# Normalised input feeding windowed single-KV-head attention and top-4 routed experts

A Trainium2 kernel in raw Bass, and a series of changes to it. Each change is traced through the code, then its result is given.

The kernel normalises 16 tiles of 128 tokens, projects queries, one key and value head and the router logits, and runs windowed attention beside a routed and a shared expert layer. Each engine has its own unrolled instruction list, and one loop over T carries maxima, scores, weighing and output projection for neighbouring tiles while VectorE advances the generator `routing()` a few steps at a time. PSUM is one tensor cut into eight banks: for example `bank[4]` holds transposed queries, `bank[5]` weighted values, and `bank[7]` late projections, the attention output and the expert row in turn. Counting semaphores alone order the engines; on TensorE the lists behind `small_free()` and `wide_free()` remember the last reader of a shared bank and wait for its count.

## The inputs

The reference program's inputs, by name, type and shape:

~~~text
L0_attn_x: float32 [4, 512, 256]
L0_attn_Wq: float32 [256, 256]
L0_attn_Wk: float32 [256, 16]
L0_attn_Wv: float32 [256, 16]
L0_attn_Wo: float32 [256, 256]
L0_attn_bo: float32 [256]
L0_ffn_router_w: float32 [256, 64]
L0_ffn_router_bias: float32 [64]
L0_ffn_wg: float32 [64, 256, 64]
L0_ffn_wu: float32 [64, 256, 64]
L0_ffn_wd: float32 [64, 64, 256]
L0_ffn_swg: float32 [2, 256, 256]
L0_ffn_swu: float32 [2, 256, 256]
L0_ffn_swd: float32 [2, 256, 256]
~~~

## The kernel

This version passes the check below. Parts that the changes do not touch are left out, as marked.

~~~python
import itertools
from contextlib import ExitStack
import numpy as np
import concourse.bass as bass
from concourse import mybir
B, L, D = 4, 512, 256
H, HD = 16, 16
ROT = HD // 4
WINDOW = 64
ROPE_BASE = 10000.0
MASKED = -1.0e9
E, F, TOPK = 64, 64, 4
S, HS = 2, 256
P = 128
NT = B * L // P
TPB = L // P
NC = D // P
QB = P // WINDOW
NBLK = NT * TOPK + E - 1
GS = 4
NGRP = -(-NBLK // GS)
NQK = (H + 1) * HD
NPROJ = NQK + HD + E
FC = S * HS // P
QPARTS = (0, 0, 0, 1, 1, 2)
KPARTS = (0, 1, 2, 0, 1, 0)
SROWS = len(QPARTS) * HD
MROWS = 2
QROWS = 16
EDGE = QROWS - 1
NQG = P // QROWS
NEAR = WINDOW + EDGE
KROWS = SROWS + MROWS + 2 * EDGE
GT = 4
WE = 2 * NC * F
EPS = 1e-5
LIFT = 2.0 ** 14
BEYOND, TAKEN = 3.0e38, -3.0e38
def layout_constants():
# ... lines 40 to 44 left out
    f32 = {
# ... lines 46 to 48 left out
        "ends": np.tile(P * np.arange(E), (P, 1)),
        "row": P * part[:, None],
    }
    b16 = {
# ... lines 53 to 55 left out
        "ramp": np.tile(np.arange(P), (P, 1)),
# ... lines 57 to 62 left out
    sees = np.tile(sees.reshape(2 * EDGE, 1, QROWS), (1, NQG * H, 1)).reshape(2 * EDGE, NQG * H * QROWS)
# ... lines 64 to 83 left out
SEMAPHORES = (
# ... lines 85 to 100 left out
    def __init__(self, t):
        self.t, self.o = t, 0
# ... lines 103 to 109 left out
def build(nc, x, Wq, Wk, Wv, Wo, bo, router_w, router_bias, wg, wu, wd, swg, swu, swd, c32, c16, edges, w32, w16, out):
    f32, bf16, f16 = mybir.dt.float32, mybir.dt.bfloat16, mybir.dt.float16
    i32, u32 = mybir.dt.int32, mybir.dt.uint32
    ALU, ACT, AX = mybir.AluOpType, mybir.ActivationFunctionType, mybir.AxisListType
    ctx = ExitStack()
    s = {n: ctx.enter_context(nc.semaphore("s_" + n)) for n in SEMAPHORES}
    def sb(name, shape, dt=f32):
        return ctx.enter_context(nc.sbuf_tensor(name, shape, dt))
    def in_steps(v, *dims):
        return bass.AP(v.tensor, v.offset, [list(v.ap[0])] + [list(d) for d in dims])
    psum = ctx.enter_context(nc.psum_tensor("bank", [P, 8 * 512], f32))
# ... lines 121 to 133 left out
    base_d = nc.dram_tensor("base_d", (NT, P, D), f32, kind="Internal").ap()
    xs_d = nc.dram_tensor("xs_d", (NT * P * TOPK, D), f32, kind="Internal").ap()
    y_d = nc.dram_tensor("y_d", (NBLK * P, D), f32, kind="Internal").ap()
# ... lines 137 to 151 left out
    EG = 8
    GW = EG * WE
# ... lines 154 to 159 left out
    VW = 2 * HD
# ... lines 161 to 171 left out
    SCORES_AT = ar.o // D
    NQ = 3
# ... lines 174 to 199 left out
    NX, NW = 8, 4
# ... lines 201 to 205 left out
    OTHER_DOWN = NT * TOPK // GS + 1
# ... lines 207 to 213 left out
    PICKS_AT = NT - 2
    aTb = yb[1][:, 0, :].rearrange("p (c n) -> p c n", c=NC)
    ob = [yb[1][:, 1 + i, :] for i in range(2)]
    XB = NT * TOPK
# ... lines 218 to 220 left out
    GN = GT * P
# ... lines 222 to 224 left out
    LATE_AT = af.o // D + E - 1
    acc = af.take(NT * D).rearrange("p (t d) -> p t d", t=NT)
    ACC_AT = af.o // D + E - 1
# ... lines 228 to 234 left out
    PER_T = QB * 2
    LOADS = {"wproj": 3 * 16, "wsh": 2 * S * 16, "wo": 4 * 16, "w": 2 * NC * 16, "wdn": 2 * 16}
    XT = lambda T: (T + 1) * PER_T
    last_fill = 1 + 2 + 2
    NHID = NT // GT * FC
    def shared_units():
        for i in range(NHID):
            yield "hidden", i
            if FC <= i < NHID - 2:
                yield "project", i - FC
        for T in range(NHID - 2 - FC, NT):
            yield "project", T
    gate_bank = lambda i: bank[(0, 1, 3)[i % 3]]
    up_bank = lambda i: bank[(4, 2, 7)[i % 3]]
    shared_bank = lambda T: bank[5 + T % 2][:, 0:D]
    FETCH_FIRST = 4
    SUM_FIRST = (10, 11, 12)
    FIRST = 10
    ROUTE = ((1, 1, 0, 1), (1, 1, 0, 0), (0, 0, 1, 1), (0, 0, 1, 0), (0, 0, 1, 1), (0, 0, 1, 0), (0, 0, 1, 1), (0, 0, 1, 0),
             (0, 0, 1, 1), (0, 0, 0, 1), (0, 0, 1, 1), (0, 0, 1, 1))
    route_at = lambda T: ROUTE[T] if T < len(ROUTE) else (0, 0, 0, 1)
    EXPERT_ROW, EXPONENTS, BIAS_AT = 13, 4, 18
    SCATTERED_AT = lambda T: 6 if T in (NT - 4, NT - 3) else 4
    NORM = ((0,), (1,), (2, 3))
    on_act = lambda T: T % TPB >= TPB // 2
    ready = lambda T: (s["normed_act" if on_act(T) else "normed"], T // TPB * (TPB // 2) + T % (TPB // 2) + 1)
    AHEAD = (2,)
    LATE_TILES = (((3,), (), (4, 5), (6,)), ((7,), (), (), (8,))) + tuple(((), (), (), (t,)) for t in range(9, NT))
    late_tile = lambda T, i: LATE_TILES[T][i] if T < len(LATE_TILES) else ()
    proj_bank = lambda T: bank[5 if T in (4, 6) else 7]
    KVR = P
    KV_AT = 2
    kvr_of = lambda T: psum[:, KV_AT * 512 + T * KVR:KV_AT * 512 + (T + 1) * KVR]
    kvr_of_tiles = lambda lo, hi: psum[:, KV_AT * 512 + lo * KVR:KV_AT * 512 + hi * KVR].rearrange("p (t n) -> p t n", n=KVR)
    BUSY = 18
    in_group = lambda G: range(G * GS, min((G + 1) * GS, NBLK))
    up_bank_of = lambda G: bank[1 + G % 2]
    y_banks = lambda G: ((bank[3], bank[5]), (bank[6], bank[7]))[G % 2]
    turn_bank = lambda b: bank[4 * (b % 2)]
    turned = lambda b: (s["gT_dve"] if b % 2 == 0 else s["gT_out"], b // 2 + 1)
    turns_of = lambda G: [[b for b in range(4 * G + 6 + 2 * k, 4 * G + 8 + 2 * k) if b < XB] for k in range(2)]
    stack_bank = lambda T: bank[4 if T else 7]
    def tensor(pe):
        small_reader = []
        wide_reader = []
        def wide_free():
            if wide_reader:
                sem, n = wide_reader[-1]
                pe.wait_ge(sem, n)
        def small_free():
            if small_reader:
                sem, n = small_reader[-1]
                pe.wait_ge(sem, n)
        def transpose_x(T):
# ... lines 289 to 295 left out
            pe.transpose(bank[T % 2][:, 0:P], x_n[b][:, t, 0::NC], ident)
            pe.transpose(bank[T % 2][:, P:2 * P], x_n[b][:, t, 1::NC], ident).then_inc(s["x_T"], 1)
        def keys_and_logits(T):
            if T == 0:
# ... lines 300 to 306 left out
        def kvr_read():
            pe.wait_ge(s["biased"], 2)
            pe.wait_ge(s["logit"], 2)
            pe.wait_ge(s["kv_out"], B)
        def busy():
            pe.wait_ge(s["fill"], 1)
            for _ in range(BUSY):
                pe.matmul(bank[4][0:SROWS, 0:5 * SROWS].rearrange("p (t n) -> p t n", n=SROWS), ktok[:, 0, 0:SROWS],
                          ktok[:, 0:5, 0:SROWS], start=True, stop=True)
        def project(T):
            if T == 4:
                kvr_read()
            if proj_bank(T) is bank[7]:
                wide_free()
                wide_reader.append((s["proj_q"], T + 1))
            elif T == 6:
                pe.wait_ge(s["proj_q"], 5)
            for c in range(NC):
                ins = pe.matmul(proj_bank(T)[:, 0:H * HD], xnT[:, c, T * P:(T + 1) * P], wproj[:, c, 0:H * HD],
                                start=c == 0, stop=c == NC - 1)
            ins.then_inc(s["proj"], 1)
        def stack(T, i):
            if T == 0 and i == 0:
                pe.wait_ge(s["c16"], 16)
                pe.wait_ge(s["fill"], 1 + 2)
            if i == 0:
                pe.wait_ge(s["q_left"], 2 * T + 2)
            if T == 0 and i == 0:
                wide_free()
                wide_reader.append((s["q_out"], 2))
            if T == 1 and i == 0:
                kvr_read()
            if T or i:
                pe.wait_ge(s["q_out"], 2 * T + i)
            o = stack_bank(T)[:, :].bitcast(bf16).rearrange("p (h n) -> p h n", n=P)
            for h in range(8):
                ins = pe.transpose(o[0:SROWS + MROWS, h, :], qrow[T % 2][:, 8 * i + h, :], identb)
            ins.then_inc(s["q_T"], 1)
        def stack_k(T):
            pe.wait_ge(s["k_split"], T // TPB + 1)
            small_free()
            pe.transpose(small16[0:SROWS + MROWS, 0:P], ktok[:, T, :], identb).then_inc(s["k_T"], 1)
            small_reader.append((s["k_out"], T + 1))
        def maxima(T, w):
            if w == 0:
                pe.wait_ge(s["k_near"], T + 1)
                pe.wait_ge(s["q_out"], 2 * T + 2)
            if T == 0 and w == 0:
                pe.wait_ge(s["edges"], 3 * 16)
            for e in range(2):
                n = PER_T * T + 2 * w + e
                if n >= 2:
                    pe.wait_ge(s["max"], n - 1)
                for i in range(4):
                    u, g = 4 * w + 2 * e + i // 2, i % 2
                    at = u % 4 * QROWS + 1
                    ins = pe.matmul(bank[e][:, i * NEAR:(i + 1) * NEAR],
                                    qS[0:KROWS, T % NQ, u, 8 * g:8 * g + 8, :].rearrange("p h q -> p (h q)"),
                                    kN[0:KROWS, near_of(T), u, at:at + NEAR], start=True, stop=True)
                ins.then_inc(s["by_query"], 1)
        def place(T):
            pe.wait_ge(s["mpart"], 2 * T + 2)
            small_free()
            maxima_of = negmax[T % 2].rearrange("p m n -> p (m n)")
            if T < NT - 1:
                pe.transpose(small16[0:MROWS * H, 0:P], maxima_of, identb).then_inc(s["max_T"], 1)
            else:
                for g in range(2):
                    ins = pe.transpose(small16[0:MROWS * NQG, g * P:(g + 1) * P], maxima_of[:, g::2], identb)
                ins.then_inc(s["max_T"], 1)
            small_reader.append((s["max_out"], T + 1))
        def scores(T, w, e):
            n = PER_T * T + 2 * w + e
            if w == 0 and e == 0:
                pe.wait_ge(s[f"placed{T % 2}"], (T // 2 + 1) * MROWS * 16)
            if n == 0:
                pe.wait_ge(s["rank_read"], 2)
            if n >= 2:
                pe.wait_ge(s["exp"], n - 1)
            for i in range(2):
                u = 4 * w + 2 * e + i
                ins = pe.matmul(bank[2 + e][:, i * 256:(i + 1) * 256], kN[0:KROWS, near_of(T), u, :],
                                qS[0:KROWS, T % NQ, u, :, :].rearrange("p h q -> p (h q)"), start=True, stop=True)
            ins.then_inc(s["by_key"], 1)
        def last_scores(w):
            T = NT - 1
# ... lines 393 to 399 left out
        def last_maxima(w):
# ... lines 401 to 403 left out
            for e in range(2):
# ... lines 405 to 408 left out
                ins.then_inc(s["by_key"], 1)
        def weigh(T, w):
            n = QB * T + w
            pe.wait_ge(s["exp"], 2 * n + 2)
            if w == 1:
                v = v0[:, T, :]
            else:
                v = v1[:, T, :]
                if T % TPB == 0:
                    pe.wait_ge(s[f"v1_{T // TPB}"], 32)
                if T:
                    pe.wait_ge(s["o_out"], T)
                else:
                    pe.wait_ge(s["proj_q"], 2 * TPB - 1)
                    pe.wait_ge(s["kv_out"], B)
            by_head = probs[n % 2].rearrange("p (u h q) -> p u h q", u=4, h=H)
            for j in range(4):
                ins = pe.matmul(bank[5][32 * j:32 * j + 32, w * 256:(w + 1) * 256], v,
                                by_head[:, :, 4 * j:4 * j + 4, :].rearrange("p u h q -> p u (h q)"), start=True, stop=True)
            ins.then_inc(s["weighted"], 1)
        def tokens(T):
            pe.wait_ge(s["o_out"], T + 1)
            small_free()
            for g in range(4):
                ins = pe.transpose(small_bank[:, g * P:(g + 1) * P], oT[:, g, :], ident)
            ins.then_inc(s["o_T"], 1)
            small_reader.append((s["a_tok"], T + 1))
        def attention(T):
            pe.wait_ge(s["a_tok"], T + 1)
            for c in range(NC):
                ins = pe.transpose(small_bank[:, c * P:(c + 1) * P], a_tok[:, c * P:(c + 1) * P], ident)
            ins.then_inc(s["a_T"], 1)
            small_reader.append((s["aT"], T + 1))
        def project_out(T):
            if T == 0:
                pe.wait_ge(s["wo"], LOADS["wo"])
            pe.wait_ge(s["aT"], T + 1)
            wide_free()
            for c in range(NC):
                ins = pe.matmul(bank[7][:, 0:D], aTb[:, c, :], wo_sb[:, c, :], start=c == 0, stop=c == NC - 1)
            ins.then_inc(s["attended"], 1)
            wide_reader.append((s["with_x"], T + 1))
        def totals():
            small_free()
            for i in range(2):
                pe.wait_ge(s["member"], i + 1)
                for t in range(8):
                    ins = pe.matmul(small_bank[:, i * E:(i + 1) * E], k16["ones"], member[:, 8 * i + t, :],
                                    start=t == 0, stop=t == 7)
            ins.then_inc(s["totals"], 1)
            small_reader.append((s["totals_read"], 1))
        def rank(i):
            pe.wait_ge(s["biased"], 1)
            pe.wait_ge(s["logit"], 1)
            pe.wait_ge(s["kv_out"], 2)
            pe.wait_ge(s["member"], i + 1)
            here = member[:, 8 * i:8 * i + 8, :]
            ranks = bank[2 + i][:, :].rearrange("p (t e) -> p t e", e=E)
            pe.matmul(ranks, k16["before"], here, start=True, stop=False, skip_group_check=True)
            for t in range(7):
                pe.matmul(ranks[:, t + 1:, :], k16["ones"], member[:, 8 * i + t, :].unsqueeze(1).to_broadcast([P, 7 - t, E]),
                          start=False, stop=False, skip_group_check=True)
            pe.matmul(ranks, k16["lift"], here, start=False, stop=True, skip_group_check=True).then_inc(s["ranked"], 1)
        def expert_row():
            pe.wait_ge(s["diag"], 1)
            wide_free()
            pe.matmul(bank[7][:, 0:P], onesf, diag, start=True, stop=True).then_inc(s["expert_row"], 1)
            wide_reader.append((s["expert_read"], 1))
        def hidden(i, half):
# ... lines 478 to 509 left out
        def turn(b):
            pe.wait_ge(s[f"xrow{b % NX}"], (b // NX + 1) * 16)
            if b >= 2:
                sem, n = turned(b - 2)
                pe.wait_ge(sem, n)
            elif b == 0:
                pe.wait_ge(s["max"], XT(NT - 1))
            else:
                pe.wait_ge(s["q_out"], 2 * NT)
            o = turn_bank(b)
            for c in range(NC):
                ins = pe.transpose(o[:, c * P:(c + 1) * P], xrow[b % NX][:, c::NC], ident)
            ins.then_inc(s["g_T"], 1)
        def turns(lo, hi):
            for b in range(lo, hi):
                turn(b)
        block_reg = [[ctx.enter_context(pe.register(f"block{n}_{i}")) for i in range(GS)] for n in range(2)]
        def find(G):
            if G == 0:
                pe.wait_ge(s["wslice"], 1)
            pe.load(block_reg[G % 2], wslice[0:1, 2, G * GS:(G + 1) * GS])
# ... lines 531 to 543 left out
        def ups(G):
            for i in in_group(G):
                up(i)
        def down(G):
# ... lines 548 to 550 left out
            if G == 1:
                pe.wait_ge(s["aT"], NT)
                pe.wait_ge(s["with_x"], NT)
            pe.wait_ge(s["h"], G + 1)
            pe.wait_ge(s["down_weights"], in_group(G).stop)
# ... lines 556 to 582 left out
        stack_k(1)
        for T in range(NT):
            maxima(T, 0)
            for t in late_tile(T, 0):
                project(t)
            if T + 1 < NT:
                stack(T + 1, 0)
            for t in late_tile(T, 1):
                project(t)
            if T > 1:
                tokens(T - 2)
            maxima(T, 1)
            for t in late_tile(T, 2):
                project(t)
            if T == 0:
                stack(1, 1)
                totals()
                for i in range(2):
                    rank(i)
            if T:
                scores(T - 1, 0, 0)
                scores(T - 1, 0, 1)
            if 0 < T < NT - 1:
                stack(T + 1, 1)
            if T > 1:
                attention(T - 2)
            if T:
                scores(T - 1, 1, 0)
                scores(T - 1, 1, 1)
            for t in late_tile(T, 3):
                project(t)
            if T == EXPERT_ROW:
                expert_row()
            place(T)
            if 0 < T < NT - 1:
                weigh(T - 1, 0)
            if T + 2 < NT:
                stack_k(T + 2)
            if 0 < T < NT - 1:
                weigh(T - 1, 1)
            if 1 < T < NT - 1:
                project_out(T - 2)
        weigh(NT - 2, 0)
        last_scores(0)
        last_maxima(0)
        weigh(NT - 2, 1)
        project_out(NT - 3)
        turns(0, 2)
        last_scores(1)
        last_maxima(1)
        tokens(NT - 2)
        weigh(NT - 1, 0)
        turns(2, 4)
        weigh(NT - 1, 1)
        attention(NT - 2)
        turns(4, 6)
# ... lines 639 to 649 left out
        for G in range(1, NGRP + 1):
# ... lines 651 to 665 left out
            for b in turns_of(G)[1]:
                turn(b)
        pe.wait_ge(s["with_x"], NT)
        shared()
    def scalar(act):
        act.dma_start(cf[:, :], c32).then_inc(s["c32"], 16)
        act.dma_start(wproj[:, :, NQK + HD:], rows(router_w)).then_inc(s["router"], 16)
        def root(n):
            ts = slice(NORM[n][0] * TPB, (NORM[n][-1] + 1) * TPB)
            act.wait_ge(s["var"], n + 1)
            act.activation(newt[:, ts], var[:, ts], ACT.Sqrt).then_inc(s["root"], 1)
# ... lines 677 to 682 left out
        def copy_xT(T):
            act.wait_ge(s["x_T"], T + 1)
            act.activation(xnT[:, :, T * P:(T + 1) * P], bank[T % 2][:, 0:D].rearrange("p (c n) -> p c n", c=NC),
                           ACT.Copy).then_inc(s["xT_out"], 1)
        def copy_q(T):
            act.wait_ge(s["proj"], T + 1)
            act.activation(qkv[:, T, 0:H * HD], proj_bank(T)[:, 0:H * HD], ACT.Copy, scale=0.5).then_inc(s["proj_q"], 1)
        def copy_kv(b):
            ts = slice(b * TPB, (b + 1) * TPB)
# ... lines 692 to 694 left out
        def copy_logits(i):
            act.wait_ge(s["biased"], i + 1)
            act.activation(logit[:, 8 * i:8 * i + 8, :], kvr_of_tiles(8 * i, 8 * i + 8)[:, :, 2 * HD:2 * HD + E],
                           ACT.Copy).then_inc(s["logit"], 1)
        def cast(T, part):
            q, qt = qk[:, T, 0:H, :], qtok[T % 2]
            n, first = QPARTS.count(part), QPARTS.index(part)
            if part == 0:
                if T >= 2:
                    act.wait_ge(s["q_T"], 2 * (T - 2) + 2)
                act.wait_ge(s["roped"], T + 1)
            else:
                act.wait_ge(s["q_left"], 2 * T + 1)
            source = q if part == 0 else rest
            act.activation(qt[:, :, first:first + n, :], source.unsqueeze(2).to_broadcast([P, H, n, HD]),
                           ACT.Copy).then_inc(s["q_part"], 1)
        def stack(T, i):
            act.wait_ge(s["q_T"], 2 * T + i + 1)
            if T >= NQ and i == 0:
                act.wait_ge(s["by_key"], XT(T - NQ))
            o = stack_bank(T)[:, :].bitcast(bf16).rearrange("p (h n) -> p h n", n=P)
            act.activation(qS[0:SROWS + MROWS, T % NQ, :, 8 * i:8 * i + 8, :].rearrange("p u h q -> p h u q"),
                           o[0:SROWS + MROWS].rearrange("p h (u q) -> p h u q", u=NQG), ACT.Copy).then_inc(s["q_out"], 1)
        def scores(T, w, e):
            n = QB * T + w
            if n >= 2 and e == 0:
                act.wait_ge(s["weighted"], n - 1)
            act.wait_ge(s["by_key"], 2 * n + e + 1)
            act.activation(probs[n % 2][:, e * 512:(e + 1) * 512], bank[2 + e][:, :], ACT.Exp).then_inc(s["exp"], 1)
        def attention(T):
            act.wait_ge(s["a_T"], T + 1)
            if T:
                act.wait_ge(s["attended"], T)
            act.activation(aTb, small_bank[:, 0:D].rearrange("p (c n) -> p c n", c=NC), ACT.Copy).then_inc(s["aT"], 1)
        def exponents():
            act.wait_ge(s["shifted"], 1)
            act.activation(expo, expo, ACT.Exp).then_inc(s["expo"], 1)
        def shared():
            for i in range(NHID):
                act.wait_ge(s["shared"], i + 1)
                if i >= 2:
                    act.wait_ge(s["ah"], i - 1)
                act.activation(th[i % 2], gate_bank(i), ACT.Tanh, scale=0.5).then_inc(s["th"], 1)
        def turn(b):
            if b == 1:
                act.wait_ge(s["q_left"], 2 * NT)
                act.wait_ge(s["weighted"], QB * (NT - 2))
            elif b == FIRST + 1:
                act.wait_ge(s["k_T"], NT)
                act.wait_ge(s["q_T"], 2 * NT)
                act.wait_ge(s["proj"], NT)
                act.wait_ge(s["weighted"], QB * NT)
            elif b in (SCORES_AT, SCORES_AT + 1):
                act.wait_ge(s["by_key"], XT(NT - 1))
                act.wait_ge(s["a_T"], NT)
                act.wait_ge(s["attended"], NT)
            act.wait_ge(s["g_T"], b + 1)
            act.activation(xall[:, b * D:(b + 1) * D], turn_bank(b)[:, 0:D], ACT.Copy).then_inc(s["gT_out"], 1)
        def silu(G):
            n = len(in_group(G)) * P
# ... lines 755 to 758 left out
        def copy_y(G):
# ... lines 760 to 766 left out
            for half, o in enumerate(y_banks(G)[0:2 if G < NGRP - 2 else 1]):
                act.activation(yb[G % 2][:, 0:n, half * P:(half + 1) * P], o[:, 0:n * P].rearrange("p (j d) -> p j d", d=P),
                               ACT.Copy).then_inc(s["y_out"], 1)
        act.wait_ge(s["v_fill"], 3)
        act.activation(unread[:, :], v1[:, 0, 0:1], ACT.Sqrt)
# ... lines 772 to 774 left out
        for T in range(NT):
# ... lines 776 to 795 left out
            if T == 12:
                cast(1, 0)
            if T == 13:
                stack(0, 0)
            if T == 14:
                cast(1, 1)
            if T == 15:
                stack(0, 1)
        copy_kv(B - 1)
        copy_logits(0)
        copy_q(AHEAD[0])
        copy_logits(1)
        for T in range(NT):
            for t in late_tile(T, 0):
                copy_q(t)
            if T + 2 < NT and T != 1:
                cast(T + 2, 0)
            if T + 1 < NT:
                stack(T + 1, 0)
            for t in late_tile(T, 1):
                copy_q(t)
            if T + 2 < NT:
                cast(T + 2, 1)
            for t in late_tile(T, 2):
                copy_q(t)
            if T == 0:
                stack(1, 1)
            if T:
                scores(T - 1, 0, 0)
                scores(T - 1, 0, 1)
            if T > 1:
                attention(T - 2)
            if T:
                scores(T - 1, 1, 0)
                scores(T - 1, 1, 1)
            for t in late_tile(T, 3):
                copy_q(t)
            if 0 < T < NT - 1:
                stack(T + 1, 1)
            if T == 0:
                cast(3, 0)
                act.wait_ge(s["c32"], 16)
                act.activation(unread[:, :], ident[:, 0:1], ACT.Exp)
            if T == EXPONENTS:
                exponents()
        scores(NT - 1, 0, 0)
        scores(NT - 1, 0, 1)
        turn(1)
        scores(NT - 1, 1, 0)
        scores(NT - 1, 1, 1)
        turn(3)
        attention(NT - 2)
        turn(5)
        act.activation(unread[:, :], ident[:, 0:1], ACT.Silu)
        turn(7)
        silu(0)
# ... lines 852 to 867 left out
    def vector(dve):
        rs_n = [0]
        def rs(ins):
            rs_n[0] += 1
            ins.then_inc(s["rs"], 1)
            dve.wait_ge(s["rs"], rs_n[0])
        def statistics(b, tiles):
            dve.wait_ge(s[f"x{b}"], 16)
            for t in tiles:
                dve.bn_stats(stats[:, b % 2 * TPB + t, :], x_in[b][:, t, :]).then_inc(s["stats"], 1)
        def moments(b):
            for t in range(TPB):
                dve.wait_ge(s["stats"], b * TPB + t + 1)
                dve.bn_aggr(mv[:, b * TPB + t, :], stats[:, b % 2 * TPB + t, :]).then_inc(s["moments"], 1)
        def variance(n):
            ts = slice(NORM[n][0] * TPB, (NORM[n][-1] + 1) * TPB)
            dve.wait_ge(s["moments"], ts.stop)
            dve.tensor_scalar(var[:, ts], mv[:, ts, 1], EPS, None, ALU.add).then_inc(s["var"], 1)
        def scale(n):
            ts = slice(NORM[n][0] * TPB, (NORM[n][-1] + 1) * TPB)
# ... lines 888 to 895 left out
        def normalize(b, n):
            dve.wait_ge(s["scaled"], 2 * n + 1)
            for t in range(TPB // 2):
                T = b * TPB + t
                dve.tensor_scalar(x_n[b][:, t, :], x_in[b][:, t, :], mv[:, T, 0:1], rstd[:, T:T + 1],
                                  ALU.subtract, ALU.mult).then_inc(s["normed"], 1)
        def stack(T):
            dve.wait_ge(s["k_T"], T + 1)
            if T == 0:
                dve.wait_ge(s["fill"], last_fill)
            else:
                dve.wait_ge(s["k_near"], T)
            dve.tensor_copy(kS[0:SROWS + MROWS, T % 2, WINDOW:], small16[0:SROWS + MROWS, 0:P])
            dve.tensor_copy(kS[0:SROWS + MROWS, (T + 1) % 2, 0:WINDOW],
                            small16[0:SROWS + MROWS, P - WINDOW:P]).then_inc(s["k_out"], 1)
        def near(T):
            there = [t for t in range(T) if near_of(t) == near_of(T)]
            if there:
                dve.wait_ge(s["by_key"], XT(there[-1]))
            dve.wait_ge(s["k_out"], T + 1)
            to, of = kN[0:SROWS + MROWS, near_of(T)], kS[0:SROWS + MROWS, T % 2, :]
            n = WINDOW // QROWS
            dve.tensor_copy(in_steps(to, (n * P, QB), (P + QROWS, n), (1, NEAR + 1)),
                            in_steps(of, (WINDOW, QB), (QROWS, n), (1, NEAR + 1))).then_inc(s["k_near"], 1)
        def leave(T, part):
            q, qt = qk[:, T, 0:H, :], qtok[T % 2]
            dve.wait_ge(s["q_part"], 2 * T + part + 1)
            if part:
                dve.wait_ge(s["q_left"], 2 * T + 1)
            dve.tensor_tensor(qt[:, :, QPARTS.index(2), :] if part else rest, rest if part else q,
                              qt[:, :, QPARTS.index(part), :], ALU.subtract).then_inc(s["q_left"], 1)
        def maxima(T, w):
            for e in range(2):
                dve.wait_ge(s["by_query"], PER_T * T + 2 * w + e + 1)
                dve.tensor_reduce(maxf[T % 2][:, w * 8 + 4 * e:w * 8 + 4 * e + 4],
                                  bank[e][:, 0:4 * NEAR].rearrange("p (g n) -> p g n", g=4), AX.X, ALU.max,
                                  negate=True).then_inc(s["max"], 1)
        def split(T):
# ... lines 934 to 939 left out
            dve.tensor_tensor(m[:, 1, :], f, m[:, 0, :], ALU.subtract).then_inc(s["mpart"], 1)
        def place(T):
            dve.wait_ge(s["max_T"], T + 1)
            if T >= 2:
                dve.wait_ge(s[f"placed{T % 2}"], T // 2 * MROWS * 16)
            if T < NT - 1:
                dve.tensor_copy(negmaxT[T % 2][0:MROWS * H, :], small16[0:MROWS * H, 0:P]).then_inc(s["max_out"], 1)
            else:
                dve.tensor_copy(last_negmaxT[0:MROWS * NQG, :], small16[0:MROWS * NQG, 0:2 * P]).then_inc(s["max_out"], 1)
        def output(T):
            dve.wait_ge(s["weighted"], QB * T + 2)
            if T:
                dve.wait_ge(s["o_T"], T)
            dve.tensor_copy(oT.rearrange("p g (a q) -> p a g q", q=QROWS),
                            bank[5][:, :].rearrange("p (a g q) -> p a g q", g=4, q=QROWS)).then_inc(s["o_out"], 1)
        def tokens(T):
            o = small_bank[:, :].rearrange("p (j c) -> p j c", c=2 * HD)
            dve.wait_ge(s["o_T"], T + 1)
            if T:
                dve.wait_ge(s["a_T"], T)
            dve.reciprocal(rden.unsqueeze(2), o[:, :, HD:HD + 1]).then_inc(s["rden"], 1)
            dve.wait_ge(s["rden"], T + 1)
            dve.tensor_tensor(a_tok.rearrange("p (j c) -> p j c", c=HD), o[:, :, 0:HD],
                              rden.unsqueeze(2).to_broadcast([P, H, HD]), ALU.mult).then_inc(s["a_tok"], 1)
        def add_x(T):
            b, t = divmod(T, TPB)
            dve.wait_ge(s["attended"], T + 1)
            if T >= 2:
                dve.wait_ge(s[f"base_stored{T % 2}"], T // 2 * 16)
            dve.tensor_tensor(ob[T % 2], bank[7][:, 0:D], x_in[b][:, t, :], ALU.add).then_inc(s["with_x"], 1)
        def turn(b):
            if b == 0:
                dve.wait_ge(s["q_part"], 2 * NT)
                dve.wait_ge(s["k_T"], NT)
                dve.wait_ge(s["weighted"], QB * (NT - 2))
            elif b == FIRST:
                dve.wait_ge(s["q_T"], 2 * NT)
                dve.wait_ge(s["proj"], NT)
                dve.wait_ge(s["weighted"], QB * NT)
            elif b in (SCORES_AT, SCORES_AT + 1):
                dve.wait_ge(s["by_key"], XT(NT - 1))
                dve.wait_ge(s["a_T"], NT)
                dve.wait_ge(s["attended"], NT)
            dve.wait_ge(s["g_T"], b + 1)
            dve.tensor_copy(xall[:, b * D:(b + 1) * D], turn_bank(b)[:, 0:D]).then_inc(s["gT_dve"], 1)
        route_n = [0]
        def chain(ins):
            route_n[0] += 1
            ins.then_inc(s["route"], 1)
            dve.wait_ge(s["route"], route_n[0])
        over_k = lambda v: v.unsqueeze(2).to_broadcast([P, NT, TOPK])
        def routing():
# ... lines 992 to 995 left out
            for i in range(2):
# ... lines 997 to 999 left out
                dve.tensor_tensor(biased[:, ts, 0:E], kvr_of_tiles(ts.start, ts.stop)[:, :, 2 * HD:2 * HD + E],
                                  bias_sb[:, :].unsqueeze(1).to_broadcast([P, 8, E]), ALU.add).then_inc(s["biased"], 1)
                dve.wait_ge(s["biased"], i + 1)
                for t in range(8 * i, 8 * i + 8):
# ... lines 1004 to 1013 left out
            dve.wait_ge(s["totals"], 1)
            dve.tensor_copy(starts, small_bank[:, 0:2 * E].rearrange("p (i e) -> p i e", i=2)).then_inc(s["totals_read"], 1)
            dve.wait_ge(s["totals_read"], 1)
            dve.memset(cmp, 1.0)
            chain(dve.tensor_tensor(total, starts[:, 0, :], starts[:, 1, :], ALU.add))
            chain(dve.tensor_tensor_scan(ends, cmp, total, 0.0, ALU.mult, ALU.add))
            chain(dve.tensor_tensor(total, ends, total, ALU.subtract))
            chain(dve.tensor_tensor(starts[:, 1, :], starts[:, 0, :], total, ALU.add))
            chain(dve.tensor_copy(starts[:, 0, :], total))
            yield
            for i in range(2):
                ts = slice(8 * i, 8 * i + 8)
                dve.wait_ge(s["ranked"], i + 1)
                dve.tensor_tensor(lifted[:, ts, :], bank[2 + i][:, :].rearrange("p (t e) -> p t e", e=E),
                                  starts[:, i, :].unsqueeze(1).to_broadcast([P, 8, E]), ALU.add).then_inc(s["rank_read"], 1)
            yield
            for i in range(2):
                ts = slice(8 * i, 8 * i + 8)
                dve.wait_ge(s["rank_read"], i + 1)
                for t in range(8 * i, 8 * i + 8):
                    ins = dve.max(pos8[:, t, :], lifted[:, t, :])
                chain(ins)
                dve.tensor_scalar(slot_i[:, ts, :], pos8[:, ts, 0:TOPK], -LIFT, None, ALU.add).then_inc(s["slots"], 1)
                yield
            chain(dve.scalar_tensor_tensor(ends, ends, 1.0, k32["ends"], ALU.max, ALU.add))
            chain(dve.tensor_scalar(cmp, ends, k32["row"], None, ALU.is_le))
            chain(dve.tensor_reduce(blk_expert, cmp, AX.X, ALU.add))
            chain(dve.tensor_scalar(blk_expert, blk_expert, float(E - 1), None, ALU.min))
            chain(dve.tensor_scalar(diag, ident, blk_expert, None, ALU.mult))
            dve.memset(onesf, 1.0).then_inc(s["diag"], 1)
            yield
            for i in range(4):
                for t in range(4 * i, 4 * i + 4):
# ... lines 1047 to 1057 left out
            dve.scalar_tensor_tensor(y_row[:, :, :], expert, float(P), pos8[:, :, 0:TOPK], ALU.mult,
                                     ALU.add).then_inc(s["rows"], 1)
            yield
            dve.wait_ge(s["expo"], 1)
# ... lines 1062 to 1087 left out
            yield
            dve.wait_ge(s["expert_row"], 1)
            dve.wait_ge(s["diag"], 1)
            dve.tensor_copy(erow, bank[7][:, 0:P]).then_inc(s["expert_read"], 1)
            dve.wait_ge(s["expert_read"], 1)
            chain(dve.tensor_scalar(wslice[0:1, 0, :], erow[0:1, :], float(WE), None, ALU.mult))
# ... lines 1094 to 1096 left out
            chain(dve.tensor_scalar(diag[0:1, :], diag[0:1, :], float(NT * TOPK - 1), None, ALU.min))
            dve.tensor_scalar(wslice[0:1, 2, :], diag[0:1, :], float(D), None, ALU.mult).then_inc(s["wslice"], 1)
        def hidden(G):
            n = len(in_group(G)) * P
# ... lines 1101 to 1111 left out
        def shared_hidden(i):
            g, k = divmod(i, FC)
            dve.wait_ge(s["th"], i + 1)
            if i >= 2:
                dve.wait_ge(s["hs"], i - 1)
            dve.scalar_tensor_tensor(ah[i % 2], th[i % 2], 1.0, gate_bank(i), ALU.add, ALU.mult).then_inc(s["ah"], 1)
            dve.wait_ge(s["ah"], i + 1)
            if k == 0 and g >= 2:
                dve.wait_ge(s["projected"], (g - 1) * GT)
            dve.scalar_tensor_tensor(hs[g % 2][:, k, :], ah[i % 2], 0.5, up_bank(i), ALU.mult, ALU.mult).then_inc(s["hs"], 1)
        def add_bias(b):
            dve.wait_ge(s["bo"], 16)
            dve.wait_ge(s[f"acc{b}"], 16)
            a = acc[:, b * TPB:(b + 1) * TPB, :]
            dve.tensor_tensor(a, a, bo_late.unsqueeze(1).to_broadcast([P, TPB, D]), ALU.add).then_inc(s["with_bo"], 1)
        def add_shared(T):
            dve.wait_ge(s["with_bo"], T // TPB + 1)
            if T in SUM_FIRST:
                dve.wait_ge(s["sum"], TOPK * (T + 1))
            dve.wait_ge(s["projected"], T + 1)
            dve.tensor_tensor(acc[:, T, :], acc[:, T, :], shared_bank(T), ALU.add).then_inc(s["based"], 1)
        def sum_up(T):
            a = acc[:, T, :]
# ... lines 1135 to 1140 left out
            for k in range(TOPK):
# ... lines 1142 to 1145 left out
                dve.scalar_tensor_tensor(a, yk[:, T, k, :], gate[:, T, k:k + 1], a, ALU.mult,
                                         ALU.add).then_inc(s["sum"], 1)
        every = range(TPB)
        statistics(0, every)
# ... lines 1150 to 1169 left out
        leave(0, 1)
        route = routing()
        next(route)
        leave(1, 0)
        next(route)
        stack(0)
        near(0)
        leave(1, 1)
        next(route)
        for T in range(NT):
            steps = route_at(T)
            if T + 1 < NT:
                stack(T + 1)
            maxima(T, 0)
            if T + 2 < NT:
                leave(T + 2, 0)
            if T > 2:
                add_x(T - 3)
            if T > 1:
                tokens(T - 2)
            for _ in range(steps[0]):
                next(route, None)
            maxima(T, 1)
            split(T)
            for _ in range(steps[1]):
                next(route, None)
            if T + 2 < NT:
                leave(T + 2, 1)
            for _ in range(steps[2]):
                next(route, None)
            place(T)
            if T == 0:
                near(1)
            for _ in range(steps[3]):
                next(route, None)
            if 0 < T < NT - 1:
                near(T + 1)
            if T:
                output(T - 1)
        turn(0)
        add_x(NT - 3)
        tokens(NT - 2)
        turn(2)
        output(NT - 1)
        turn(4)
        add_x(NT - 2)
        tokens(NT - 1)
        turn(6)
        hidden(0)
        turn(8)
        for G in range(1, NGRP + 1):
# ... lines 1221 to 1252 left out
    def gpsimd(pool):
# ... lines 1254 to 1264 left out
        def prep(ins):
            prep_n[0] += 1
            ins.then_inc(s["prep"], 1)
            pool.wait_ge(s["prep"], prep_n[0])
# ... lines 1269 to 1289 left out
        def rotate(T):
# ... lines 1291 to 1302 left out
            yield
            pool.tensor_tensor(x12[:, :, 1], rope[0][:, :, 1], rope[1][:, :, 0], ALU.add).then_inc(s["roped"], 1)
            yield
        def scatter():
            pool.wait_ge(s["normed"], NT // 2)
            pool.wait_ge(s["normed_act"], NT // 2)
            for T in range(NT):
                b, t = divmod(T, TPB)
                pool.wait_ge(s["slots"], T // (NT // 2) + 1)
                for k in range(TOPK):
                    pool.indirect_dma_start(out=xs_d, out_offset=bass.IndirectOffsetOnAxis(ap=slot_i[:, T, k:k + 1], axis=0),
                                            in_=x_n[b][:, t, :], in_offset=None).then_inc(s["scattered"], 16)
                    yield
        expert_reg, down_reg = [[[ctx.enter_context(pool.register(f"{what}{n}_{i}")) for i in range(GS)] for n in range(2)]
                                for what in ("expert", "down")]
        def find_expert(G):
            pool.load(expert_reg[G % 2], wslice[0:1, 0, G * GS:(G + 1) * GS])
        def find_down(G):
            pool.load(down_reg[G % 2], wslice[0:1, 1, G * GS:(G + 1) * GS])
# ... lines 1322 to 1354 left out
        def rotate_whole(T):
            for _ in rotate(T):
                pass
# ... lines 1358 to 1366 left out
        for T in range(NT):
            pieces = rotate(T + TPB) if T < NT - TPB else iter(())
            for i in range(SCATTERED_AT(T)):
                if T > 0:
# ... lines 1371 to 1374 left out
                    else:
                        pool.wait_ge(s["weighted"], QB * (T - 1) + min(i, 4) - 2)
                next(slots, None)
                next(pieces, None)
# ... lines 1379 to 1390 left out
        def fetch(T, k, of):
            pool.indirect_dma_start(out=yk[:, T, k, :], out_offset=None, in_=of,
                                    in_offset=bass.IndirectOffsetOnAxis(ap=y_row[:, T, k:k + 1], axis=0)
                                    ).then_inc(s[f"fetched{T}" if T < NT - 1 else f"last_fetched{k}"], 16)
# ... lines 1395 to 1403 left out
    def sync(sp):
        def load_x(b):
            sp.dma_start(x_in[b], x_b[b]).then_inc(s[f"x{b}"], 16)
        def load_experts(groups):
            for i in groups:
# ... lines 1409 to 1433 left out
        for g in range(4):
            r = g % 2 * 4 * HD
            sp.dma_start(wo_sb[r:r + 4 * HD, g // 2, :], heads[g]).then_inc(s["wo"], 16)
        for _ in load_experts(range(2)):
            pass
# ... lines 1439 to 1445 left out
        def load_down(groups):
            for j in groups:
# ... lines 1448 to 1450 left out
                for h in range(2):
                    sp.dma_start(wdn_v[h * F:(h + 1) * F, es],
                                 wd[es, :, h * P:(h + 1) * P].rearrange("e f d -> f e d")).then_inc(s[f"wdn{j}"], 16)
                    yield
        def place(T):
            sp.wait_ge(s["max_out"], T + 1)
            if T >= NQ:
                sp.wait_ge(s["by_key"], XT(T - NQ))
            for i in range(MROWS):
                dst = qS[SROWS + i:SROWS + i + 1, T % NQ, :, :, :].rearrange("o u (g h) q -> o (u g) (h q)", g=2)
                sp.dma_start(dst, negmaxT[T % 2][i * H:(i + 1) * H, :]).then_inc(s[f"placed{T % 2}"], 16)
        def store_base(T):
            sp.wait_ge(s["with_x"], T + 1)
            sp.dma_start(base_d[T], ob[T % 2]).then_inc(s[f"base_stored{T % 2}"], 16)
        def load_block(b):
            if b == 0:
# ... lines 1467 to 1473 left out
        def load_blocks(lo, hi):
            for b in range(lo, hi):
                load_block(b)
# ... lines 1477 to 1481 left out
        DOWN_AT, NEXT_DOWN_AT = 7, 12
        for T in range(NT):
            if T == NT - 1:
                load_blocks(0, NX)
                sp.wait_ge(s["with_x"], 3 * TPB)
                last_group = load_experts((EG - 1,))
                next(last_group)
# ... lines 1489 to 1577 left out
_INS = ["x", "Wq", "Wk", "Wv", "Wo", "bo", "router_w", "router_bias", "wg", "wu", "wd", "swg", "swu", "swd"]
def kernel(**inputs):
# ... lines 1580 to 1586 left out
    args = [nc.dram_tensor(n, a.shape, mybir.dt.from_np(a.dtype), kind="ExternalInput").ap() for n, a in arrays.items()]
    out = nc.dram_tensor("out_0", (B, L, D), mybir.dt.float32, kind="ExternalOutput").ap()
# ... lines 1589 to 1592 left out
~~~

## The check

Each version is built for the chip and then run in the instruction-level simulator with its race detector on. The run must end, and the outputs must be finite and agree with the reference within bounds. A version can fail by a data race (a PSUM bank conflict among them), a semaphore race, a deadlock, NaN or inf, wrong values, a read of memory that it has not written, or a refusal by the build. The simulator fills memory that was never written with NaN and refuses most reads of bytes that still belong to an earlier tile.

## Change 1, to the kernel above

~~~diff
--- before.py
+++ after.py
@@ -250,16 +250,15 @@
     FETCH_FIRST = 4
     SUM_FIRST = (10, 11, 12)
     FIRST = 10
-    ROUTE = ((1, 1, 0, 1), (1, 1, 0, 0), (0, 0, 1, 1), (0, 0, 1, 0), (0, 0, 1, 1), (0, 0, 1, 0), (0, 0, 1, 1), (0, 0, 1, 0),
-             (0, 0, 1, 1), (0, 0, 0, 1), (0, 0, 1, 1), (0, 0, 1, 1))
-    route_at = lambda T: ROUTE[T] if T < len(ROUTE) else (0, 0, 0, 1)
+    ROUTE = ((1, 1, 1), (1, 0, 1))
+    route_at = lambda T: ROUTE[T] if T < len(ROUTE) else (0, 0, 2 - T % 2 if T < 12 else 1)
     EXPERT_ROW, EXPONENTS, BIAS_AT = 13, 4, 18
     SCATTERED_AT = lambda T: 6 if T in (NT - 4, NT - 3) else 4
     NORM = ((0,), (1,), (2, 3))
     on_act = lambda T: T % TPB >= TPB // 2
     ready = lambda T: (s["normed_act" if on_act(T) else "normed"], T // TPB * (TPB // 2) + T % (TPB // 2) + 1)
     AHEAD = (2,)
-    LATE_TILES = (((3,), (), (4, 5), (6,)), ((7,), (), (), (8,))) + tuple(((), (), (), (t,)) for t in range(9, NT))
+    LATE_TILES = (((3,), (), (4, 5), (6,)), ((7,), (), (), (8,))) + tuple(((), (), (t,), ()) for t in range(9, NT))
     late_tile = lambda T, i: LATE_TILES[T][i] if T < len(LATE_TILES) else ()
     proj_bank = lambda T: bank[5 if T in (4, 6) else 7]
     KVR = P
@@ -595,31 +594,29 @@
             for t in late_tile(T, 2):
                 project(t)
             if T == 0:
-                stack(1, 1)
                 totals()
                 for i in range(2):
                     rank(i)
             if T:
                 scores(T - 1, 0, 0)
                 scores(T - 1, 0, 1)
-            if 0 < T < NT - 1:
-                stack(T + 1, 1)
             if T > 1:
                 attention(T - 2)
+            if T + 1 < NT:
+                stack(T + 1, 1)
             if T:
                 scores(T - 1, 1, 0)
                 scores(T - 1, 1, 1)
             for t in late_tile(T, 3):
                 project(t)
-            if T == EXPERT_ROW:
-                expert_row()
             place(T)
             if 0 < T < NT - 1:
                 weigh(T - 1, 0)
+                weigh(T - 1, 1)
+            if T == EXPERT_ROW:
+                expert_row()
             if T + 2 < NT:
                 stack_k(T + 2)
-            if 0 < T < NT - 1:
-                weigh(T - 1, 1)
             if 1 < T < NT - 1:
                 project_out(T - 2)
         weigh(NT - 2, 0)
@@ -826,14 +823,14 @@
             if T > 1:
                 attention(T - 2)
             if T:
+                scores(T - 1, 0, 1)
                 scores(T - 1, 1, 0)
                 scores(T - 1, 1, 1)
             for t in late_tile(T, 3):
                 copy_q(t)
-            if 0 < T < NT - 1:
+            if T + 1 < NT:
                 stack(T + 1, 1)
             if T == 0:
-                cast(3, 0)
                 act.wait_ge(s["c32"], 16)
                 act.activation(unread[:, :], ident[:, 0:1], ACT.Exp)
             if T == EXPONENTS:
@@ -1026,9 +1023,6 @@
                 dve.wait_ge(s["ranked"], i + 1)
                 dve.tensor_tensor(lifted[:, ts, :], bank[2 + i][:, :].rearrange("p (t e) -> p t e", e=E),
                                   starts[:, i, :].unsqueeze(1).to_broadcast([P, 8, E]), ALU.add).then_inc(s["rank_read"], 1)
-            yield
-            for i in range(2):
-                ts = slice(8 * i, 8 * i + 8)
                 dve.wait_ge(s["rank_read"], i + 1)
                 for t in range(8 * i, 8 * i + 8):
                     ins = dve.max(pos8[:, t, :], lifted[:, t, :])
@@ -1195,14 +1189,10 @@
                 next(route, None)
             if T + 2 < NT:
                 leave(T + 2, 1)
+            place(T)
             for _ in range(steps[2]):
                 next(route, None)
-            place(T)
-            if T == 0:
-                near(1)
-            for _ in range(steps[3]):
-                next(route, None)
-            if 0 < T < NT - 1:
+            if T + 1 < NT:
                 near(T + 1)
             if T:
                 output(T - 1)
~~~

The change shortens ROUTE to three steps, merges two routing stages, moves late projections earlier, and reorders stack, scores, weigh, expert_row and place calls across three engines. Two things are to be checked: whether ScalarE issues each cast(T, 0), stack(T, 1) and scores(T, w, e) exactly once so q_part, q_out and exp match their waits, and whether rank_read reaches 2 without depending on scores(0, 0, 0).

ScalarE's loop keeps `if T == 0:` with `stack(1, 1)` ahead of the scores block, and its tail now reads `if T + 1 < NT:` with `stack(T + 1, 1)`, which is also taken at T = 0. So `stack(1, 1)` is issued twice with only `copy_q(6)` between. Both wait for q_T 4 and both write the second half of tile 1 in `qS`. `copy_q(6)` waits for proj 7, and `project(6)` has waited for ScalarE only up to proj_q 5, the copy of tile 4, issued before either. No wait orders the two writes of `qS`, a data race. The extra q_out also lets TensorE's `stack(2, 1)` pass its wait for 5 before `stack(2, 0)` is copied.

For rank_read, `rank` posts ranked at T = 0, `scores(0, 0, 0)` comes at T = 1, and the merged stage waits for ranked and, of VectorE's own counts, rank_read and route.

Two more faults begin at T = 1, after the race. `cast(3, 0)` is gone, so `leave(3, 0)` wants q_part 7 of 6 while `cast(3, 1)` wants q_left 7. `scores(T - 1, 0, 1)` is issued twice.

Verdict: it fails with a data race.

Result: the version failed with a data race.

~~~text
RaceCondition: Single-core race (core 0)
WRITE(xall) without proper synchronization with prior op WRITE(xall) which is Activation instruction #52, but this WRITE is only synchronized with Activation instructions through #50.
Prior Instruction I-4956 : ACT Activation wait:S[s_q_T]>=4 out=[dt.bfloat16@xall_set+19424:[[32768, 98], [16, 8], [256, 8], [1, 16]]] in=[dt.bfloat16@bank_set+4096:[[8192, 98], [1, 1024]], 0, 1, 0] func=ActivationFunctionType.Copy  update:S[s_q_out]++1
Current Instruction I-4960 : ACT Activation wait:S[s_q_T]>=4 out=[dt.bfloat16@xall_set+19424:[[32768, 98], [16, 8], [256, 8], [1, 16]]] in=[dt.bfloat16@bank_set+4096:[[8192, 98], [1, 1024]], 0, 1, 0] func=ActivationFunctionType.Copy  update:S[s_q_out]++1
~~~

## Change 2, to the kernel above

~~~diff
--- before.py
+++ after.py
@@ -250,18 +250,18 @@
     FETCH_FIRST = 4
     SUM_FIRST = (10, 11, 12)
     FIRST = 10
-    ROUTE = ((1, 1, 0, 1), (1, 1, 0, 0), (0, 0, 1, 1), (0, 0, 1, 0), (0, 0, 1, 1), (0, 0, 1, 0), (0, 0, 1, 1), (0, 0, 1, 0),
-             (0, 0, 1, 1), (0, 0, 0, 1), (0, 0, 1, 1), (0, 0, 1, 1))
-    route_at = lambda T: ROUTE[T] if T < len(ROUTE) else (0, 0, 0, 1)
+    ROUTE = ((1, 1, 1), (1, 0, 1))
+    route_at = lambda T: ROUTE[T] if T < len(ROUTE) else (0, 0, 2 - T % 2 if T < 12 else 1)
     EXPERT_ROW, EXPONENTS, BIAS_AT = 13, 4, 18
     SCATTERED_AT = lambda T: 6 if T in (NT - 4, NT - 3) else 4
     NORM = ((0,), (1,), (2, 3))
     on_act = lambda T: T % TPB >= TPB // 2
     ready = lambda T: (s["normed_act" if on_act(T) else "normed"], T // TPB * (TPB // 2) + T % (TPB // 2) + 1)
     AHEAD = (2,)
-    LATE_TILES = (((3,), (), (4, 5), (6,)), ((7,), (), (), (8,))) + tuple(((), (), (), (t,)) for t in range(9, NT))
+    LATE_TILES = (((3,), (), (4, 5), (6,)), ((7,), (), (), (8,))) + tuple(((), (), (t,), ()) for t in range(9, NT))
     late_tile = lambda T, i: LATE_TILES[T][i] if T < len(LATE_TILES) else ()
     proj_bank = lambda T: bank[5 if T in (4, 6) else 7]
+    out_bank = bank[7][:, D:2 * D]
     KVR = P
     KV_AT = 2
     kvr_of = lambda T: psum[:, KV_AT * 512 + T * KVR:KV_AT * 512 + (T + 1) * KVR]
@@ -443,11 +443,11 @@
             if T == 0:
                 pe.wait_ge(s["wo"], LOADS["wo"])
             pe.wait_ge(s["aT"], T + 1)
-            wide_free()
+            if T:
+                pe.wait_ge(s["with_x"], T)
             for c in range(NC):
-                ins = pe.matmul(bank[7][:, 0:D], aTb[:, c, :], wo_sb[:, c, :], start=c == 0, stop=c == NC - 1)
+                ins = pe.matmul(out_bank, aTb[:, c, :], wo_sb[:, c, :], start=c == 0, stop=c == NC - 1)
             ins.then_inc(s["attended"], 1)
-            wide_reader.append((s["with_x"], T + 1))
         def totals():
             small_free()
             for i in range(2):
@@ -595,14 +595,13 @@
             for t in late_tile(T, 2):
                 project(t)
             if T == 0:
-                stack(1, 1)
                 totals()
                 for i in range(2):
                     rank(i)
             if T:
                 scores(T - 1, 0, 0)
                 scores(T - 1, 0, 1)
-            if 0 < T < NT - 1:
+            if T + 1 < NT:
                 stack(T + 1, 1)
             if T > 1:
                 attention(T - 2)
@@ -611,8 +610,6 @@
                 scores(T - 1, 1, 1)
             for t in late_tile(T, 3):
                 project(t)
-            if T == EXPERT_ROW:
-                expert_row()
             place(T)
             if 0 < T < NT - 1:
                 weigh(T - 1, 0)
@@ -620,6 +617,8 @@
                 stack_k(T + 2)
             if 0 < T < NT - 1:
                 weigh(T - 1, 1)
+            if T == EXPERT_ROW:
+                expert_row()
             if 1 < T < NT - 1:
                 project_out(T - 2)
         weigh(NT - 2, 0)
@@ -808,7 +807,7 @@
         for T in range(NT):
             for t in late_tile(T, 0):
                 copy_q(t)
-            if T + 2 < NT and T != 1:
+            if T + 2 < NT:
                 cast(T + 2, 0)
             if T + 1 < NT:
                 stack(T + 1, 0)
@@ -818,8 +817,6 @@
                 cast(T + 2, 1)
             for t in late_tile(T, 2):
                 copy_q(t)
-            if T == 0:
-                stack(1, 1)
             if T:
                 scores(T - 1, 0, 0)
                 scores(T - 1, 0, 1)
@@ -830,10 +827,9 @@
                 scores(T - 1, 1, 1)
             for t in late_tile(T, 3):
                 copy_q(t)
-            if 0 < T < NT - 1:
+            if T + 1 < NT:
                 stack(T + 1, 1)
             if T == 0:
-                cast(3, 0)
                 act.wait_ge(s["c32"], 16)
                 act.activation(unread[:, :], ident[:, 0:1], ACT.Exp)
             if T == EXPONENTS:
@@ -966,7 +962,7 @@
             dve.wait_ge(s["attended"], T + 1)
             if T >= 2:
                 dve.wait_ge(s[f"base_stored{T % 2}"], T // 2 * 16)
-            dve.tensor_tensor(ob[T % 2], bank[7][:, 0:D], x_in[b][:, t, :], ALU.add).then_inc(s["with_x"], 1)
+            dve.tensor_tensor(ob[T % 2], out_bank, x_in[b][:, t, :], ALU.add).then_inc(s["with_x"], 1)
         def turn(b):
             if b == 0:
                 dve.wait_ge(s["q_part"], 2 * NT)
@@ -1026,9 +1022,6 @@
                 dve.wait_ge(s["ranked"], i + 1)
                 dve.tensor_tensor(lifted[:, ts, :], bank[2 + i][:, :].rearrange("p (t e) -> p t e", e=E),
                                   starts[:, i, :].unsqueeze(1).to_broadcast([P, 8, E]), ALU.add).then_inc(s["rank_read"], 1)
-            yield
-            for i in range(2):
-                ts = slice(8 * i, 8 * i + 8)
                 dve.wait_ge(s["rank_read"], i + 1)
                 for t in range(8 * i, 8 * i + 8):
                     ins = dve.max(pos8[:, t, :], lifted[:, t, :])
@@ -1183,8 +1176,6 @@
             maxima(T, 0)
             if T + 2 < NT:
                 leave(T + 2, 0)
-            if T > 2:
-                add_x(T - 3)
             if T > 1:
                 tokens(T - 2)
             for _ in range(steps[0]):
@@ -1195,14 +1186,12 @@
                 next(route, None)
             if T + 2 < NT:
                 leave(T + 2, 1)
+            place(T)
+            if T > 2:
+                add_x(T - 3)
             for _ in range(steps[2]):
                 next(route, None)
-            place(T)
-            if T == 0:
-                near(1)
-            for _ in range(steps[3]):
-                next(route, None)
-            if 0 < T < NT - 1:
+            if T + 1 < NT:
                 near(T + 1)
             if T:
                 output(T - 1)
~~~

The change gives project_out and add_x the second half of bank[7] as out_bank, shortens ROUTE, merges two routing stages, and reorders several calls. Two things are to be checked: whether with_x alone guards out_bank while proj_q and expert_read guard columns 0:D of bank[7], and whether rank_read reaches 2 on VectorE without depending on scores(0, 0, 0), which waits for it.

`project_out` now waits for with_x itself and no longer enters it in `wide_reader`, so the newest entry when `expert_row` calls `wide_free()` is proj_q 16 from `project(15)`. At T = 13 VectorE issues `place(13)`, then `add_x(10)`, which reads `out_bank`. TensorE issues `place(13)`, `weigh(12, 0)`, `stack_k(15)`, `weigh(12, 1)`, `expert_row()`. Its newest wait on VectorE is max_out 14 in `stack_k(15)`, posted by `place(13)`, just ahead of `add_x(10)`. diag 1 was posted at least three yields before the wait on expert_row, hence before step 13. On TensorE, with_x 11 is first awaited by `project_out(11)`, behind `expert_row`.

So the matmul can write `bank[7][:, 0:P]` while `add_x(10)` reads columns D:2D. The PSUM page of the Trainium skill says disjoint columns of one bank and quadrant still collide. `project_out(11)` likewise ignores expert_read while `erow` is copied, but it is issued after `expert_row`.

For rank_read, the merged stage waits for ranked, which `rank` posts at T = 0, ahead of `scores(0, 0, 0)`.

Verdict: it fails with a data race.

Result: the version failed with a data race.

~~~text
PsumBankConflict: PSUM bank conflict (core 0): PE WRITE(bank) and the earlier DVE READ(bank) both use PSUM bank 7, partitions 0-31, and nothing orders them: the earlier instruction is DVE instruction #418 and engine PE is only synchronized with DVE instructions through #417. Two engines may not access one 2048-byte PSUM bank within the same 32-partition quadrant at the same time, reads included and whether or not their bytes overlap (here partitions 0-127 on DVE and 0-127 on PE): the bank is one single-ported RAM per partition and the hardware does not arbitrate. On trn2 the NEFF runs to completion and NRT reports TRAINIUM_NC_ERROR_TYPE_PSUM_COLLISION (NRT_EXEC_COMPLETED_WITH_ERR, code 1004), a colliding read can return corrupted data and a colliding Activation or DVE write is mostly dropped; measured for every pairing of a PE write, an Activation read or write and a DVE read or write in one block, clean across quadrants and across banks. Order the two with a semaphore wait, or put them on different banks. (neuron-cc's scheduler fences such pairs, in a pass concourse does not run; Tile serializes the accesses to each PSUM bank.)
[cut]
~~~

## Change 3, to the kernel above

~~~diff
--- before.py
+++ after.py
@@ -259,7 +259,7 @@
     on_act = lambda T: T % TPB >= TPB // 2
     ready = lambda T: (s["normed_act" if on_act(T) else "normed"], T // TPB * (TPB // 2) + T % (TPB // 2) + 1)
     AHEAD = (2,)
-    LATE_TILES = (((3,), (), (4, 5), (6,)), ((7,), (), (), (8,))) + tuple(((), (), (), (t,)) for t in range(9, NT))
+    LATE_TILES = (((3,), (), (4, 5), (6,)), ((7,), (), (), (8,))) + tuple(((), (), (t,), ()) for t in range(9, NT))
     late_tile = lambda T, i: LATE_TILES[T][i] if T < len(LATE_TILES) else ()
     proj_bank = lambda T: bank[5 if T in (4, 6) else 7]
     KVR = P
~~~

The change moves the projections of tiles 9 onward, and their copy_q calls, from the last late_tile slot of a step to the one before scores(T - 1, 0, 0). Two things are to be checked: whether the with_x count that wide_free awaits before bank[7] is rewritten arrives without needing that projection, and whether project and copy_q keep the same tile order for proj and proj_q.

For T = 3 to 8, when `project(T + 7)` calls `wide_free()` the newest entry is `project_out(T - 3)`'s, with_x T - 2. `add_x(T - 3)` posts it in VectorE's step T. Ahead of it VectorE waits for k_T T + 2 and attended T - 2, both from TensorE's step T - 1, for by_query 4T + 2 from `maxima(T, 0)`, and for q_part 2T + 5 from `cast(T + 2, 0)`. That cast precedes `copy_q(T + 7)` on ScalarE, and its q_T 2T + 2 comes from `stack(T, 1)` in step T - 1; its roped T + 3 belongs to tile T + 2, projected before tile T + 7. The base_stored wait concerns tile T - 5, added in step T - 2. None of this needs `project(T + 7)`. At T = 2 the entry is proj_q 9, from `copy_q(8)` in step 1.

`project` and `copy_q` both walk `late_tile`, and each step from T = 2 to 8 still holds one tile, 9 to 15 ascending. `project(t)` raises proj to t + 1, the count `copy_q(t)` awaits. `project_out(T - 2)` then finds proj_q T + 8 as the newest entry, so `bank[7]` is rewritten only after the copy.

Verdict: it passes the check.

Result: the version passed the check.

## Change 4, to the kernel above

~~~diff
--- before.py
+++ after.py
@@ -611,15 +611,14 @@
                 scores(T - 1, 1, 1)
             for t in late_tile(T, 3):
                 project(t)
-            if T == EXPERT_ROW:
-                expert_row()
             place(T)
             if 0 < T < NT - 1:
                 weigh(T - 1, 0)
+                weigh(T - 1, 1)
+            if T == EXPERT_ROW:
+                expert_row()
             if T + 2 < NT:
                 stack_k(T + 2)
-            if 0 < T < NT - 1:
-                weigh(T - 1, 1)
             if 1 < T < NT - 1:
                 project_out(T - 2)
         weigh(NT - 2, 0)
@@ -726,6 +725,12 @@
             if T:
                 act.wait_ge(s["attended"], T)
             act.activation(aTb, small_bank[:, 0:D].rearrange("p (c n) -> p c n", c=NC), ACT.Copy).then_inc(s["aT"], 1)
+        def output(T):
+            act.wait_ge(s["weighted"], QB * T + 2)
+            if T:
+                act.wait_ge(s["o_T"], T)
+            act.activation(oT.rearrange("p g (a q) -> p a g q", q=QROWS),
+                           bank[5][:, :].rearrange("p (a g q) -> p a g q", g=4, q=QROWS), ACT.Copy).then_inc(s["o_act"], 1)
         def exponents():
             act.wait_ge(s["shifted"], 1)
             act.activation(expo, expo, ACT.Exp).then_inc(s["expo"], 1)
~~~

The change issues both weigh calls together on TensorE, moves expert_row after them, and defines an output function on ScalarE that signals o_act. Two things are to be checked: whether expert_row is reached without needing VectorE to pass its routing wait on expert_row, and whether each bank[5] result is still copied to oT once and signalled on the o_out that weigh and tokens await.

At T = 13 `place(13)`, `weigh(12, 0)` and `weigh(12, 1)` now stand before `expert_row()`. `place(13)` awaits mpart 28 from `split(13)` and aT 12. The weighs await o_out 12 from VectorE's step 12, v1_3 from DMAs, and exp 50 and 52 from ScalarE, whose by_key counts TensorE posts ahead of `place(13)`. The list entry is with_x 11, from `add_x(10)` early in VectorE's step 13. VectorE's routing step at T >= 12 is only `(0, 0, 0, 1)`, behind `split` and `place`. Its wait for expert_row cannot fall in step 12, since `near(13)` follows that step and `maxima(13, 0)`, ahead of `expert_row()` in the passing kernel, needs it. So everything `expert_row()` awaits is issued before VectorE's wait.

VectorE still calls `output(T - 1)` once per tile and posts o_out. The diff defines ScalarE's `output` and adds no call, so it issues nothing on o_act. `weigh(T - 1, 0)` awaits o_out T - 1 before writing `bank[5]`, `weigh(T - 1, 1)` follows on the same queue into the other 256 columns, and `output` waits for both with weighted QB * T + 2.

Verdict: it passes the check.

Result: the version passed the check.

## Change 5, to the kernel above

~~~diff
--- before.py
+++ after.py
@@ -250,9 +250,8 @@
     FETCH_FIRST = 4
     SUM_FIRST = (10, 11, 12)
     FIRST = 10
-    ROUTE = ((1, 1, 0, 1), (1, 1, 0, 0), (0, 0, 1, 1), (0, 0, 1, 0), (0, 0, 1, 1), (0, 0, 1, 0), (0, 0, 1, 1), (0, 0, 1, 0),
-             (0, 0, 1, 1), (0, 0, 0, 1), (0, 0, 1, 1), (0, 0, 1, 1))
-    route_at = lambda T: ROUTE[T] if T < len(ROUTE) else (0, 0, 0, 1)
+    ROUTE = ((1, 1, 1), (1, 0, 1))
+    route_at = lambda T: ROUTE[T] if T < len(ROUTE) else (0, 0, 2 - T % 2 if T < 12 else 1)
     EXPERT_ROW, EXPONENTS, BIAS_AT = 13, 4, 18
     SCATTERED_AT = lambda T: 6 if T in (NT - 4, NT - 3) else 4
     NORM = ((0,), (1,), (2, 3))
@@ -595,14 +594,13 @@
             for t in late_tile(T, 2):
                 project(t)
             if T == 0:
-                stack(1, 1)
                 totals()
                 for i in range(2):
                     rank(i)
             if T:
                 scores(T - 1, 0, 0)
                 scores(T - 1, 0, 1)
-            if 0 < T < NT - 1:
+            if T + 1 < NT:
                 stack(T + 1, 1)
             if T > 1:
                 attention(T - 2)
@@ -611,8 +609,6 @@
                 scores(T - 1, 1, 1)
             for t in late_tile(T, 3):
                 project(t)
-            if T == EXPERT_ROW:
-                expert_row()
             place(T)
             if 0 < T < NT - 1:
                 weigh(T - 1, 0)
@@ -620,6 +616,8 @@
                 stack_k(T + 2)
             if 0 < T < NT - 1:
                 weigh(T - 1, 1)
+            if T == EXPERT_ROW:
+                expert_row()
             if 1 < T < NT - 1:
                 project_out(T - 2)
         weigh(NT - 2, 0)
@@ -808,7 +806,7 @@
         for T in range(NT):
             for t in late_tile(T, 0):
                 copy_q(t)
-            if T + 2 < NT and T != 1:
+            if T + 2 < NT:
                 cast(T + 2, 0)
             if T + 1 < NT:
                 stack(T + 1, 0)
@@ -818,8 +816,6 @@
                 cast(T + 2, 1)
             for t in late_tile(T, 2):
                 copy_q(t)
-            if T == 0:
-                stack(1, 1)
             if T:
                 scores(T - 1, 0, 0)
                 scores(T - 1, 0, 1)
@@ -830,10 +826,9 @@
                 scores(T - 1, 1, 1)
             for t in late_tile(T, 3):
                 copy_q(t)
-            if 0 < T < NT - 1:
+            if T + 1 < NT:
                 stack(T + 1, 1)
             if T == 0:
-                cast(3, 0)
                 act.wait_ge(s["c32"], 16)
                 act.activation(unread[:, :], ident[:, 0:1], ACT.Exp)
             if T == EXPONENTS:
@@ -1026,9 +1021,6 @@
                 dve.wait_ge(s["ranked"], i + 1)
                 dve.tensor_tensor(lifted[:, ts, :], bank[2 + i][:, :].rearrange("p (t e) -> p t e", e=E),
                                   starts[:, i, :].unsqueeze(1).to_broadcast([P, 8, E]), ALU.add).then_inc(s["rank_read"], 1)
-            yield
-            for i in range(2):
-                ts = slice(8 * i, 8 * i + 8)
                 dve.wait_ge(s["rank_read"], i + 1)
                 for t in range(8 * i, 8 * i + 8):
                     ins = dve.max(pos8[:, t, :], lifted[:, t, :])
@@ -1195,14 +1187,12 @@
                 next(route, None)
             if T + 2 < NT:
                 leave(T + 2, 1)
+            place(T)
+            if T > 2:
+                add_x(T - 3)
             for _ in range(steps[2]):
                 next(route, None)
-            place(T)
-            if T == 0:
-                near(1)
-            for _ in range(steps[3]):
-                next(route, None)
-            if 0 < T < NT - 1:
+            if T + 1 < NT:
                 near(T + 1)
             if T:
                 output(T - 1)
~~~

The change shortens ROUTE, merges two routing stages, moves stack, cast and expert_row calls, and places an add_x(T - 3) call after place(T) on VectorE. Two things are to be checked: whether rank_read reaches 2 without depending on scores(0, 0, 0), and whether with_x rises exactly once per tile, so that ob and bank[7] are handed over only when add_x has finished with them.

TensorE issues `rank(0)` and `rank(1)` at T = 0, and `scores(0, 0, 0)` with its wait for rank_read 2 at T = 1. The merged stage waits for ranked and its own rank_read and posts one count per pass. None of those waits is answered by `scores(0, 0, 0)`.

VectorE's step still has `add_x(T - 3)` ahead of `tokens(T - 2)`, and the diff adds a second call behind `place(T)`. At T = 3 the first `add_x(0)` posts with_x 1, which lets `project(10)` overwrite `bank[7]`, and ScalarE's `copy_q(10)` reads it behind `scores(2, 1, 1)`. The second `add_x(0)` waits only for attended 1, long reached. `place(3)` before it awaits max_T 4. TensorE's `place(3)` has waited for ScalarE up to aT 2, from `attention(1)`, which precedes `copy_q(10)`.

So VectorE and ScalarE read `bank[7]` unordered; the Trainium skill, under PSUM, counts two reads as a collision. The sum also takes tile 10's queries for attention. With_x 2 is reached early as well, by this second `add_x(0)`.

Verdict: it fails with a data race.

Result: the version failed with a data race.

~~~text
PsumBankConflict: PSUM bank conflict (core 0): DVE READ(bank) and the earlier Activation READ(bank) both use PSUM bank 7, partitions 0-31, and nothing orders them: the earlier instruction is Activation instruction #83 and engine DVE is only synchronized with Activation instructions through #80. Two engines may not access one 2048-byte PSUM bank within the same 32-partition quadrant at the same time, reads included and whether or not their bytes overlap (here partitions 0-127 on Activation and 0-127 on DVE): the bank is one single-ported RAM per partition and the hardware does not arbitrate. On trn2 the NEFF runs to completion and NRT reports TRAINIUM_NC_ERROR_TYPE_PSUM_COLLISION (NRT_EXEC_COMPLETED_WITH_ERR, code 1004), a colliding read can return corrupted data and a colliding Activation or DVE write is mostly dropped; measured for every pairing of a PE write, an Activation read or write and a DVE read or write in one block, clean across quadrants and across banks. Order the two with a semaphore wait, or put them on different banks. (neuron-cc's scheduler fences such pairs, in a pass concourse does not run; Tile serializes the accesses to each PSUM bank.)
[cut]
~~~

## Change 6, to the kernel above

~~~diff
--- before.py
+++ after.py
@@ -595,17 +595,16 @@
             for t in late_tile(T, 2):
                 project(t)
             if T == 0:
-                stack(1, 1)
                 totals()
                 for i in range(2):
                     rank(i)
             if T:
                 scores(T - 1, 0, 0)
                 scores(T - 1, 0, 1)
-            if 0 < T < NT - 1:
-                stack(T + 1, 1)
             if T > 1:
                 attention(T - 2)
+            if T + 1 < NT:
+                stack(T + 1, 1)
             if T:
                 scores(T - 1, 1, 0)
                 scores(T - 1, 1, 1)
~~~

The change moves TensorE's stack(T + 1, 1) behind attention(T - 2), and stack(1, 1) behind totals and rank in the first step. Two things are to be checked: whether totals, rank and attention can proceed without ScalarE passing a stack that waits on q_T, and whether stack(T + 1, 1) still writes bank[4] only after q_out shows the previous half was copied.

At T = 0 TensorE now issues `totals()`, `rank(0)`, `rank(1)`, `stack(1, 1)`. The first three await k_out 2, member, biased, logit 1 and kv_out 2; ScalarE's share is posted before its loop. VectorE in front of `place(0)` needs q_part 5 and 6, from `cast(2, 0)` and `cast(2, 1)`, both ahead of ScalarE's `stack(1, 1)`. That copy posts only q_out 4, which TensorE awaits in step 1, and the next wait, proj 7 of `copy_q(6)`, follows rank in both orders. For T >= 2 `attention(T - 2)` awaits a_tok T - 1. `tokens(T - 2)` on VectorE needs o_T T - 1 and a_T T - 2, issued earlier by TensorE, and `leave(T + 2, 0)` ahead of it needs a cast whose q_T 2T + 2 is posted in step T - 1. ScalarE's own `stack(T + 1, 1)` comes near the end of its step, behind its `attention(T - 2)`, so no wait runs backwards.

The guard `pe.wait_ge(s["q_out"], 2 * T + i)` sits inside `stack`, so it moves along. `stack(T + 1, 1)` awaits 2T + 3: two copies for each of tiles 0 to T, plus `stack(T + 1, 0)`. It is issued once per T from 0 to 14, leaving q_T at 2T + 4, the count ScalarE awaits before reading `bank[4]`.

Verdict: it passes the check.

Result: the version passed the check.
